# A change to a kernel

A Trainium2 kernel in raw Bass. Each change is traced through the code before it is run; then its result is given, and at the end why.

## The reference

~~~python
import numpy as np
import jax
import jax.numpy as jnp
def _softmax(x, axis=-1):
    return jax.nn.softmax(x, axis=axis)
def _gelu(x):
    return jax.nn.gelu(x, approximate=True)
def _silu(x):
    return jax.nn.silu(x)
def _sigmoid(x):
    return jax.nn.sigmoid(x)
def _layernorm(x, axis=-1, eps=1e-05):
    m = jnp.mean(x, axis=axis, keepdims=True)
    v = jnp.var(x, axis=axis, keepdims=True)
    return (x - m) / jnp.sqrt(v + eps)
def _scatter_add(tgt, idx, src, axis=0):
    return tgt.at[idx].add(src)
def _segment_sum(src, seg, n):
    return jax.ops.segment_sum(src, seg, n)
kernel_name = 'mk_prb_d1_jaxref_r8_dc11f1'
def setup_inputs(seed: int=0):
    np.random.seed(seed)
    _w = jnp.asarray
    def _L0_attn_setup():
        import jax, jax.numpy as jnp
        import numpy as np
        D_MODEL = 128
        SCALE = float(np.sqrt(D_MODEL))
        key = jax.random.key(seed)
        k1, k2, k3 = jax.random.split(key, 3)
        input_data = jax.random.normal(k1, (4, 256, D_MODEL), dtype=jnp.float32)
        qk = jax.random.normal(k2, (D_MODEL, D_MODEL), dtype=jnp.float32) / SCALE
        ov = jax.random.normal(k3, (D_MODEL, D_MODEL), dtype=jnp.float32) / SCALE
        return {'input_data': input_data, 'qk': qk, 'ov': ov}
    _L0_attn_in = _L0_attn_setup()
    def _L0_ffn_setup():
        import jax, jax.numpy as jnp
        import numpy as np
        B, S, D, F, E = (8, 128, 128, 512, 8)
        EPS = 1e-05
        key = jax.random.key(seed)
        ks = jax.random.split(key, 4)
        s = 0.02
        return {'input_features': jax.random.normal(ks[0], (B, S, D), jnp.float32), 'centroids': jax.random.normal(ks[1], (E, D), jnp.float32) * 0.1, 'ln_g': jnp.ones((E, D), jnp.float32), 'ln_b': jnp.zeros((E, D), jnp.float32), 'w1': jax.random.normal(ks[2], (E, D, F), jnp.float32) * s, 'b1': jnp.zeros((E, F), jnp.float32), 'w2': jax.random.normal(ks[3], (E, F, D), jnp.float32) * s, 'b2': jnp.zeros((E, D), jnp.float32)}
    _L0_ffn_in = _L0_ffn_setup()
    _d = {'L0_attn_input_data': _L0_attn_in['input_data'], 'L0_attn_qk': _L0_attn_in['qk'], 'L0_attn_ov': _L0_attn_in['ov'], 'L0_ffn_centroids': _L0_ffn_in['centroids'], 'L0_ffn_ln_g': _L0_ffn_in['ln_g'], 'L0_ffn_ln_b': _L0_ffn_in['ln_b'], 'L0_ffn_w1': _L0_ffn_in['w1'], 'L0_ffn_b1': _L0_ffn_in['b1'], 'L0_ffn_w2': _L0_ffn_in['w2'], 'L0_ffn_b2': _L0_ffn_in['b2']}
    _x0 = _d['L0_attn_input_data']
    _d['L0_attn_input_data'] = jax.random.normal(jax.random.fold_in(jax.random.key(seed), 1), (2, 2048, 128), dtype=_x0.dtype)
    del _x0
    return _d
def reference(L0_attn_input_data, L0_attn_qk, L0_attn_ov, L0_ffn_centroids, L0_ffn_ln_g, L0_ffn_ln_b, L0_ffn_w1, L0_ffn_b1, L0_ffn_w2, L0_ffn_b2):
    def _L0_attn_ref(input_data, qk, ov):
        import jax, jax.numpy as jnp
        import numpy as np
        D_MODEL = 128
        SCALE = float(np.sqrt(D_MODEL))
        S = input_data.shape[1]
        scores = jnp.einsum('bsd,de,bte->bst', input_data, qk, input_data) / SCALE
        causal = jnp.tril(jnp.ones((S, S), dtype=bool))
        scores = jnp.where(causal, scores, -jnp.inf)
        attn = jax.nn.softmax(scores, axis=-1)
        return jnp.einsum('bst,btd,de->bse', attn, input_data, ov)
    def _L0_ffn_ref(input_features, centroids, ln_g, ln_b, w1, b1, w2, b2):
        import jax, jax.numpy as jnp
        import numpy as np
        B, S, D, F, E = (8, 128, 128, 512, 8)
        EPS = 1e-05
        x = input_features.reshape(-1, D)
        aff = jax.lax.stop_gradient(x @ centroids.T)
        eid = jnp.argmax(aff, axis=-1)
        alpha = jax.nn.sigmoid(jnp.sum(x * centroids[eid], axis=-1, keepdims=True))
        mu = jnp.mean(x, axis=-1, keepdims=True)
        var = jnp.mean((x - mu) ** 2, axis=-1, keepdims=True)
        xn = (x - mu) * jax.lax.rsqrt(var + EPS)
        xln = xn * ln_g[eid] + ln_b[eid]
        onehot = jax.nn.one_hot(eid, E, dtype=x.dtype)
        ffn = jnp.zeros_like(x)
        for e in range(E):
            h = jax.nn.relu(xln @ w1[e] + b1[e])
            ffn = ffn + onehot[:, e:e + 1] * (h @ w2[e] + b2[e])
        out = x + alpha * ffn
        return out.reshape(input_features.shape)
    x = L0_attn_input_data
    xn = _layernorm(x, axis=-1)
    x = x + _L0_attn_ref(xn, L0_attn_qk, L0_attn_ov) + _L0_ffn_ref(xn, L0_ffn_centroids, L0_ffn_ln_g, L0_ffn_ln_b, L0_ffn_w1, L0_ffn_b1, L0_ffn_w2, L0_ffn_b2)
    return x
_drawn_inputs = setup_inputs
def setup_inputs(seed=0):
    import zlib
    import numpy as np
    out = dict(_drawn_inputs(seed))
    spreads = {'L0_ffn_ln_g': (1.0, 0.6),
     'L0_ffn_ln_b': (0.0, 2.0),
     'L0_ffn_b1': (0.0, 0.635),
     'L0_ffn_b2': (0.0, 0.1)}
    factors = {}
    for name, (base, spread) in spreads.items():
        noise = np.random.default_rng([zlib.crc32(name.encode()), seed]).standard_normal(out[name].shape)
        drawn = base * np.exp(spread * noise) if base else spread * noise
        out[name] = jnp.asarray(drawn.astype(out[name].dtype))
    for name, factor in factors.items():
        out[name] = (out[name] * factor).astype(out[name].dtype)
    return out
~~~

## The kernel

This version passes the check below. Parts that the changes do not touch are left out, as marked.

~~~python
import concourse.bass as bass
from concourse import mybir
from contextlib import ExitStack
F32 = mybir.dt.float32
F16 = mybir.dt.float16
BF16 = mybir.dt.bfloat16
I32 = mybir.dt.int32
U32 = mybir.dt.uint32
ALU = mybir.AluOpType
ACT = mybir.ActivationFunctionType
AX = mybir.AxisListType
P = 128
EPS = 1e-5
W_SCALE = 16.0
QK_SCALE = 64.0
SHIFT = 32.0
MASK = -1e30
LAST = P - 1
def flat(ap):
    return ap.rearrange("p a b -> p (a b)")
def build(nc, x, qk, ov, cent, ln_g, ln_b, w1, b1, w2, b2, sorted_x, sorted_y, out):
    B, S, D = x.shape
    E, _, F = w1.shape
    assert D == P
    N = B * S
    NT = N // P
# ... lines 27 to 32 stand in the diff
    FT = 2
    FW = FT * P
    NS = NT // FT + E
    UNITS = [GT * (g + 1) for g in range(BG)]
    STEPS = sum(UNITS)
    SCALE = float(D) ** -0.5
    x_t = x.rearrange("b (t p) d -> p (b t) d", p=P)
    out_t = out.rearrange("b (t p) d -> p (b t) d", p=P)
    with ExitStack() as ctx:
        def sb(name, shape, dt=F32):
            return ctx.enter_context(nc.sbuf_tensor(name, shape, dt))
        def sem(name):
            return ctx.enter_context(nc.semaphore(name))
        x_sb = sb("x_sb", [P, NT, P])
        xn = sb("xn", [P, NT, P])
        yg = xn
        xa_hi = sb("xa_hi", [P, NT, P], F16)
        xa_lo = sb("xa_lo", [P, NT, P], F16)
        x2 = sb("x2", [P, NT, 2 * P], F16)
        kT_hi = sb("kT_hi", [P, N], F16)
        kT_lo = sb("kT_lo", [P, N], F16)
        qT_hi = sb("qT_hi", [P, N], F16)
# ... lines 55 to 61 stand in the diff
        b2_sb = sb("b2_sb", [2, E * P])
        b2_hi = sb("b2_hi", [2, E * P], F16)
        b2_lo = sb("b2_lo", [2, E * P])
        b2_hl = sb("b2_hl", [2, E * P], F16)
# ... lines 66 to 79 left out
        onesf = sb("onesf", [P, P])
        ones16 = sb("ones16", [P, P], F16)
        upper = sb("upper", [P, P], F16)
# ... lines 83 to 89 left out
        aff = sb("aff", [P, NT, E])
        amax = sb("amax", [P, NT])
        eneg = sb("eneg", [P, NT])
        alpha = sb("alpha", [P, NT])
        hit = sb("hit", [P, NT, E])
        rank_w = sb("rank_w", [P, E])
        onehot = sb("onehot", [P, NT, E])
# ... lines 97 to 108 stand in the diff
        slot_hit = sb("slot_hit", [1, NS, E])
        tile_ef = sb("tile_ef", [1, NS])
        tile_e = sb("tile_e", [1, NS + 4], I32)
        zero = sb("zero", [P, 2 * P], F16)
        row_max = sb("row_max", [P, GT, BG])
# ... lines 114 to 120 left out
        xs_sb = sb("xs_sb", [P, 2, FT, 2 * P], F16)
        x2T = sb("x2T", [P, 2, 2 * FW], F16)
        h_hi = sb("h_hi", [P, 2, FC * FW], F16)
# ... lines 124 to 140 stand in the diff
        s_small = sem("s_small")
        s_smallc = sem("s_smallc")
        s_xa = sem("s_xa")
        s_basep = sem("s_basep")
        s_x2hi = sem("s_x2hi")
        s_xahi = sem("s_xahi")
        s_xalo = sem("s_xalo")
# ... lines 148 to 155 left out
        s_qlo = sem("s_qlo")
        s_affp = sem("s_affp")
        s_Ae = sem("s_Ae")
        s_w1p = sem("s_w1p")
# ... lines 160 to 163 left out
        s_cnt = sem("s_cnt")
        s_onehot = sem("s_onehot")
        s_pos = sem("s_pos")
        s_tile_e = sem("s_tile_e")
# ... lines 168 to 190 left out
        s_gath = sem("s_gath")
        s_sum = sem("s_sum")
        s_out = sem("s_out")
# ... lines 194 to 199 stand in the diff
        s_Aw = sem("s_Aw")
        s_amax = sem("s_amax")
        def tile(t, i, n=P):
            return flat(t[:, bass.ds(i, 1), :])
        def most(t, g):
            return t[:, bass.ds(g * GT, GT), 0:LAST]
        xn_g, hi_g, lo_g, x_g = (t[:].rearrange("p (g t) d -> p g (t d)", t=GT) for t in (xn, xa_hi, xa_lo, x_sb))
# ... lines 207 to 221 left out
        def of(t):
            return t.n if isinstance(t.reg, int) else t.reg + t.n
# ... lines 224 to 227 left out
        def ticks(eng, tick):
            for n in range(LAGS):
                tick(Tick(0, n))
            with eng.Fori(LAGS // 2, NG // 2) as r:
                for u in range(2):
# ... lines 233 to 248 stand in the diff
                             w2[e, :, :].rearrange("(c p) d -> p c d", p=P)).then_inc(s_wl[1][u], 16)
            sp.wait_ge(s_zero, 1)
            sp.dma_start(sorted_x.rearrange("(p a) d -> p a d", p=P),
                         zero[:, :].unsqueeze(1).broadcast_to([P, NS * FT, 2 * P])).then_inc(s_zeroed, 16)
            sp.wait_ge(s_scat, 16 * NT)
            src = sorted_x.rearrange("(k t p) d -> k p t d", p=P, t=FT)
            dst = sorted_y.rearrange("(k t p) d -> k p t d", p=P, t=FT)
            def block_of(t, k):
                return (t[bass.ds(k, 1), :, :, :]).rearrange("k p t d -> p (k t) d")
            def load_sorted(k, u):
                sp.dma_start(xs_sb[:, u, :, :], block_of(src, k)).then_inc(s_xs[u], 16)
# ... lines 260 to 275 left out
            for g in range(NG):
                if g < NG - 1:
                    sp.wait_ge(s_sum, g + 1)
                else:
                    sp.wait_ge(s_sum_last, 1)
                sp.dma_start(out_t[:, g * GT:(g + 1) * GT, :], x_sb[:, g * GT:(g + 1) * GT, :]).then_inc(s_out, 16)
            sp.wait_ge(s_out, 16 * NG)
        @block.gpsimd
        def _(pool):
            pool.memset(zero[:], 0.0).then_inc(s_zero, 1)
            pool.memset(onesf[:], 1.0).then_inc(s_const, 1)
            for dst, value in ((xa_hi[:, :, LAST:P], 1.0), (xa_lo[:, :, LAST:P], 0.0),
                               (x2[:, :, LAST:P], 1.0), (x2[:, :, 2 * P - 1:2 * P], 0.0)):
                pool.memset(dst, value).then_inc(s_const, 1)
# ... lines 290 to 301 stand in the diff
                               pattern=row, channel_multiplier=-1).then_inc(s_const, 1)
            pool.affine_select(out=ident16[:], in_=onesf[:], compare_op=ALU.is_equal, fill=0.0, base=0,
                               pattern=row, channel_multiplier=-1).then_inc(s_const, 1)
            pool.affine_select(out=upper[:], in_=onesf[:], compare_op=ALU.is_gt, fill=0.0, base=0,
                               pattern=row, channel_multiplier=-1).then_inc(s_const, 1)
            pool.affine_select(out=ones16[:], in_=onesf[:], compare_op=ALU.is_ge, fill=0.0, base=0,
                               pattern=row, channel_multiplier=0).then_inc(s_const, 1)
            pool.affine_select(out=mask_qk[:], in_=CT[:], compare_op=ALU.is_ge, fill=MASK, base=0,
# ... lines 310 to 323 stand in the diff
                if is_in(t):
                    pool.wait_ge(s_xa, of(t) + 1)
                    u = par(t)
                    if is_in(t - 2):
                        wait(pool, s_x2lo, of(t) - 1)
# ... lines 329 to 349 stand in the diff
                pool.indirect_dma_start(out=yg[:, i, :], out_offset=None, in_=sorted_y[:, :],
                                        in_offset=bass.IndirectOffsetOnAxis(
                                            ap=pos[:, i:i + 1], axis=0)).then_inc(s_gath, 16)
            pool.wait_ge(s_gath, 16 * NT)
            yg_g = yg[:].rearrange("p (g t) d -> p g (t d)", t=GT)
            with pool.Fori(0, NG - 1) as g:
                y = yg[:, bass.ds(g * GT, GT), :]
                pool.tensor_tensor(out=y, in0=y, in1=alpha[:, bass.ds(g * GT, GT)].unsqueeze(2).broadcast_to([P, GT, P]),
                                   op=ALU.mult).then_inc(s_yal, 1)
                pool.wait_ge(s_yal, g + 1)
# ... lines 360 to 367 stand in the diff
            def link(ins):
                chain[0] += 1
# ... lines 370 to 376 stand in the diff
                for t in range(h * H, (h + 1) * H):
                    v.bn_aggr(mv[:, t, :], stats[:, t, :]).then_inc(s_ag, 1)
                v.wait_ge(s_ag, (h + 1) * H)
            def variances(h):
                a = slice(h * H, (h + 1) * H)
                var = mv[:, a, 1:2].rearrange("p a b -> p (a b)")
                link(v.tensor_scalar(vs[:, 0, 0, a], var, EPS, None, ALU.add))
                link(v.reciprocal(nw[:, 0, 0, a], vs[:, 0, 0, a]))
                link(v.tensor_tensor(nw[:, 0, 1, a], nw[:, 0, 0, a], var, ALU.mult))
                v.tensor_scalar(vs[:, 0, 1, a], nw[:, 0, 1, a], EPS, None, ALU.add).then_inc(s_dve_roots, 1)
            def inverse_roots(h):
                a = slice(h * H, (h + 1) * H)
                v.wait_ge(s_actc, h + 1)
                v.wait_ge(s_dve_roots, h + 1)
                link(v.reciprocal(rs[:, :, a], vs[:, 1, :, a]))
                link(v.tensor_tensor(nw[:, 0, :, a], rs[:, :, a], rs[:, :, a], ALU.mult))
                link(v.tensor_tensor(nw[:, 1, :, a], nw[:, 0, :, a], vs[:, 0, :, a], ALU.mult))
                link(v.tensor_scalar(nw[:, 0, :, a], nw[:, 1, :, a], -0.5, 1.5, ALU.mult, ALU.add))
# ... lines 395 to 410 stand in the diff
                v.tensor_scalar(cent_hi[:], bank[4][:, 0:E], QK_SCALE, None, ALU.mult).then_inc(s_halves, 1)
                v.wait_ge(s_halves, 2)
                v.scalar_tensor_tensor(out=G_lo[:], in0=bank[3][:, 0:P], scalar=QK_SCALE, in1=G_hi[:],
# ... lines 414 to 419 stand in the diff
                    on = bass.ds(g * GT, GT)
                    to = xn[:, on, :]
                    v.tensor_tensor(to, x_sb[:, on, :], mv[:, on, 0:1].broadcast_to(grp), ALU.subtract).then_inc(s_centred, 1)
                    v.wait_ge(s_centred, g + 1)
# ... lines 424 to 431 stand in the diff
                if is_in(t - 2):
                    g = of(t - 2)
                    v.wait_ge(s_w1hi, g + 1)
                    v.scalar_tensor_tensor(out=tile(w1_hl, g)[:, F:2 * F], in0=bank[5 + par(t)][:], scalar=W_SCALE,
                                           in1=tile(w1_hl, g)[:, 0:F], op0=ALU.mult, op1=ALU.subtract).then_inc(s_w1lo, 1)
                if is_in(t):
                    g = of(t)
                    A = A_e[:, par(t), :]
                    v.tensor_scalar(A, CT[:], smallT[:, bass.ds(g + E, 1)], None, ALU.mult).then_inc(s_Aw, 1)
                    v.wait_ge(s_Aw, g + 1)
                    v.tensor_copy(A[:, LAST:P], smallT[:, bass.ds(g + 2 * E, 1)]).then_inc(s_Ae, 1)
                if is_in(t - 4):
                    g = of(t - 4)
                    v.wait_ge(s_qhi, g + 1)
                    v.scalar_tensor_tensor(out=cols(qT_lo, g), in0=bank[2 + par(t)][:], scalar=1.0 / QK_SCALE,
# ... lines 447 to 499 stand in the diff
                                bank[2 + par][:, 0:width], AX.X, ALU.max).then_inc(s_max, 1)
            def shift(b, g, units_done, nth):
                v.wait_ge(s_max, units_done)
# ... lines 503 to 507 left out
                v.tensor_scalar(neg_max[:, :, LAST], m, -1.0, SHIFT, ALU.mult, ALU.add).then_inc(s_neg, 1)
                v.wait_ge(s_negT, nth + 1)
                q = qT_hi[96:P, (b * BG + g) * GW:(b * BG + g + 1) * GW]
                v.tensor_tensor(q, q, bank[5][96:P, :], ALU.add).then_inc(s_shift, 1)
            def weights_low(n, par, off):
                v.wait_ge(s_exp, n + 1)
                wait(v, s_pvlo, n - 1)
                v.tensor_tensor(p_lo[:, par, off:GW], p_sb[:, par, off:GW], p_hi[:, par, off:GW],
                                ALU.subtract).then_inc(s_plo, 1)
            def attention(b):
                n0 = b * STEPS
# ... lines 519 to 524 stand in the diff
                    if g:
                        with v.Fori(0, g) as c:
                            for i in range(GT):
# ... lines 528 to 534 left out
                    if more:
                        for i in range(GT):
                            reduce_unit(u0 + (g + 1) * GT + i, i % 2, i, g + 1, (i + 1) * P)
                        u0 += GT * (g + 2)
                        shift(b, g + 1, u0, b * BG + g + 1)
# ... lines 540 to 545 stand in the diff
                        link(v.reciprocal(inv_den[:, f, :], o[:, :, P]))
                        for t in range(2):
                            dst = x_sb[:, (b * BG + g) * GT + f * 2 + t, :]
                            ins = v.scalar_tensor_tensor(out=dst, in0=o[:, t, 0:P], scalar=inv_den[:, f, t:t + 1], in1=dst,
                                                         op0=ALU.mult, op1=ALU.add)
                        ins.then_inc(s_att, 1)
            def ffn():
                def lows(k, u):
                    v.wait_ge(s_hhi, k + 1)
                    v.scalar_tensor_tensor(out=h_lo[:, u, :], in0=hidden_ps[u], scalar=0.0, in1=h_hi[:, u, :],
                                           op0=ALU.max, op1=ALU.subtract).then_inc(s_hlo, 1)
# ... lines 557 to 571 left out
            def last_group():
                v.wait_ge(s_gath, 16 * NT)
                v.wait_ge(s_att, 2 * NG)
                for i in range((NG - 1) * GT, NT):
# ... lines 576 to 583 stand in the diff
        @block.scalar
# ... lines 585 to 597 stand in the diff
                    a.wait_ge(s_xa, g + 1)
                    a.activation(most(xa_hi, g), most(xn, g), ACT.Copy).then_inc(s_xahi, 1)
# ... lines 600 to 605 stand in the diff
                    for half, to, s in ((0, kT_hi, s_khi), (1, kT_lo, s_klo)):
                        a.activation(cols(to, g), bank[par(t)][:].bitcast(F16)[:, half * GW:(half + 1) * GW],
                                     ACT.Copy).then_inc(s, 1)
                if is_in(t - 1):
                    g = of(t - 1)
                    a.wait_ge(s_w1p, g + 1)
                    a.activation(tile(w1_hl, g)[:, 0:F], bank[5 + par(t - 1)][:], ACT.Copy, scale=W_SCALE).then_inc(s_w1hi, 1)
                    a.wait_ge(s_x2f, g + 1)
                    a.activation(x2[:, bass.ds(g * GT, GT), 0:LAST], x2_f[:, par(t - 1), :, 0:LAST], ACT.Copy).then_inc(s_x2hi, 1)
                if is_in(t - 3):
                    g = of(t - 3)
# ... lines 617 to 626 stand in the diff
                wait(a, s_plo, n - 1)
                a.activation(p_hi[:, par, off:GW], bank[par][:, off:GW], ACT.Exp, scale=SCALE).then_inc(s_phi, 1)
                a.activation(p_sb[:, par, off:GW], bank[par][:, off:GW], ACT.Exp, scale=SCALE).then_inc(s_exp, 1)
            def attention(b):
                n0 = b * STEPS
                for g in range(BG):
                    if g:
# ... lines 634 to 639 stand in the diff
                    a.wait_ge(s_pvlo, n0)
                    if b * BG + g:
                        a.wait_ge(s_fin, 2 * (b * BG + g))
                    a.activation(oT[:], bank[4][:], ACT.Copy).then_inc(s_oT, 1)
            def ffn():
# ... lines 645 to 647 left out
                def rows(k, u):
# ... lines 649 to 651 left out
                    a.activation(y_sb[:, u, :], bank[4 + u][:, 0:FT * P], ACT.Copy,
                                 scale=1.0 / (W_SCALE * W_SCALE)).then_inc(s_ysb, 1)
# ... lines 654 to 659 left out
                        highs(r * 2 + (u + 1), 1 - u)
                        rows(r * 2 + u, u)
                highs(NS - 1, 1)
# ... lines 663 to 674 stand in the diff
            mm(bank[2][:, 0:P], CT[:], ov_sb[:], start=True, stop=True).then_inc(s_small, 1)
            pe.wait_ge(s_smallc, 4)
            mm(bank[4][:, 0:E], CT[:], smallT[:, 0:E], start=True, stop=True)
            mm(bank[3][:, 0:P], U_sb[:], CT[:], start=True, stop=True).then_inc(s_small, 1)
            pe.wait_ge(s_smallc, 6)
            def tick(t):
                if is_in(t - 3):
# ... lines 682 to 695 left out
                    m.then_inc(s_affp, 1)
                if is_in(t - 2):
                    g = of(t - 2)
                    pe.wait_ge(s_xalo, g + 1)
                    for half, x16 in enumerate((xa_hi, xa_lo)):
                        for i in range(GT):
                            c = half * GW + i * P
                            m = pe.transpose(bank[par(t)][:].bitcast(F16)[:, c:c + P], tile(x16, g * GT + i), ident16[:])
                    m.then_inc(s_kp, 1)
# ... lines 705 to 722 stand in the diff
                diag = width is not None
                w = width or GW
                dst = bank[2 + par][:, 0:w]
                first = mm(dst, qT_hi[:, q:q + P], kT_hi[:, bass.ds(c * GW + b * S, w)], start=True, stop=not diag)
                if diag:
                    mm(bank[2 + par][:, w - P:w], ident16[:], mask_qk[:], start=False, stop=True).then_inc(s_max_mm, 1)
# ... lines 729 to 731 left out
            def mmk(*args, **kw):
                pe_last[0] = pe.matmul(*args, **kw)
                return pe_last[0]
# ... lines 735 to 740 stand in the diff
                t.then_inc(s_negT, 1)
            def scores(n, b, g, par, j, off):
                wait(pe, s_exp, n - 1)
                q = slice((b * BG + g) * GW + off, (b * BG + g + 1) * GW)
                k = bass.ds(j * P + b * S, P) if not isinstance(j, int) else slice(b * S + j * P, b * S + (j + 1) * P)
                dst = bank[par][:, off:GW]
# ... lines 747 to 755 left out
            def weighted(n, b, g, par, j, off):
                first = isinstance(j, int) and j == 0
                if first:
                    wait(pe, s_oT, b * BG + g)
# ... lines 760 to 762 left out
                mm(to, rows(xa_lo, b, j), w, start=False, stop=False, skip_group_check=True).then_inc(s_pv, 1)
            def weighted_low(n, b, g, par, j, off):
                pe.wait_ge(s_plo, n + 1)
                last = isinstance(j, int) and j == g * GT + GT - 1
                mm(bank[4][:, off:GW], rows(xa_hi, b, j), p_lo[:, par, off:GW], start=False, stop=last,
                   skip_group_check=True).then_inc(s_pvlo, 1)
            def project(b, g):
                nth = b * BG + g
                pe.wait_ge(s_oT, nth + 1)
                if nth:
                    pe.wait_ge(s_att, 2 * nth)
                for f in range(2):
                    for t in range(2):
                        i = f * 2 + t
                        m = mm(bank[6 + f][:, t * (P + 1):(t + 1) * (P + 1)], oT[:, i * P:(i + 1) * P], ovC[:],
                               start=True, stop=True)
                    m.then_inc(s_fin, 1)
            def attention(b):
# ... lines 781 to 785 left out
                for g in range(BG):
                    more = g + 1 < BG
                    diag = g * GT
                    def step(c, i, first=False):
# ... lines 790 to 798 left out
                    pe.wait_ge(s_shift, b * BG + g + 1)
                    scores(n0, b, g, 0, 0, 0)
                    for i in range(GT - 1 if g else GT):
                        step(0, i, first=(i == 0))
                    if g > 1:
                        with pe.Fori(1, g) as c:
# ... lines 805 to 810 stand in the diff
                            step(g, i)
                    weighted_low(n0 + diag + GT - 1, b, g, 1, diag + GT - 1, (GT - 1) * P)
# ... lines 813 to 819 left out
            def ffn():
# ... lines 821 to 830 left out
                def hidden(k, u, e):
                    pe.wait_ge(s_x2T, k + 1)
                    wait(pe, s_hlo, k - 1)
                    for c in range(FC):
                        dst = hidden_ps[u][:, c * FW:(c + 1) * FW]
# ... lines 836 to 890 left out
def kernel(**inputs):
# ... lines 892 to 902 left out
    E = inputs['L0_ffn_w1'].shape[0]
# ... lines 904 to 910 left out
~~~

## The check

Each version is built for the chip and then run in the instruction-level simulator with its race detector on. The run must end, and the outputs must be finite and agree with the reference within bounds. A version can fail by a data race, a semaphore race, a deadlock, NaN or inf, wrong values, a read of memory that it has not written, or a refusal by the build. The simulator fills memory that was never written with NaN and refuses most reads of bytes that still belong to an earlier tile. The race detector takes semaphore waits and drains, with what follows from them, as order. Queue order serves between TensorE's matmuls and transposes, except in the row-tile case below; on another engine it does not order a compute instruction's write after an earlier compute instruction's read, whatever the distance. It also counts as data races, when nothing orders them, two engines on one PSUM bank and 32-partition quadrant, reads included; two matmuls from different row tiles of one tiling mode into one bank and quadrant; and two Pool instructions in which different Q7 cores both read or both write the same 16 partitions, the cores being counted from each operand's start partition. A wait on an engine's compute instruction covers its earlier compute instructions. Most reads of SBUF or PSUM bytes last written under another tensor's name are refused, padding included.

## Change 1, to the kernel above

~~~diff
--- before.py
+++ after.py
@@ -27,6 +27,7 @@
     GT = 4
     GW = GT * P
     NG = N // GW
+    NQ = 4
     BG = S // GW
     BT = S // P
     FC = F // P
@@ -55,7 +56,11 @@
         qT_lo = sb("qT_lo", [P, N], F16)
         w1_raw = sb("w1_raw", [P, 2, F])
         w2_raw = sb("w2_raw", [P, 2, F])
-        b1_raw = sb("b1_raw", [1, 2, F])
+        b1_sb = sb("b1_sb", [2 * E, F])
+        b1_hi = sb("b1_hi", [2 * E, F], F16)
+        b1_hl = sb("b1_hl", [2 * E, F], F16)
+        pick_b1 = sb("pick_b1", [2 * E, E, P], F16)
+        pick_wide = sb("pick_wide", [2 * E, E, P], F16)
         x2_f = sb("x2_f", [P, 2, GT, P])
         w1_hl = sb("w1_hl", [P, E, 2 * F], F16)
         w2_hl = sb("w2_hl", [P, E, 2 * F], F16)
@@ -97,12 +102,10 @@
         onehot16 = sb("onehot16", [P, NT, E], F16)
         cum = sb("cum", [P, 2, NT, E])
         below = sb("below", [P, NT, E])
-        cnt = sb("cnt", [P, E])
-        cnt_i = sb("cnt_i", [P, E], I32)
-        tiles_i = sb("tiles_i", [P, E], I32)
         tiles_f = sb("tiles_f", [P, E])
         tcum = sb("tcum", [P, 2, E])
         base = sb("base", [P, E])
+        base_rows = sb("base_rows", [P, E])
         posf = sb("posf", [P, NT])
         pos = sb("pos", [P, NT], U32)
         slot = sb("slot", [1, NS, E])
@@ -124,17 +127,16 @@
         h_lo = sb("h_lo", [P, 2, FC * FW], F16)
         y_sb = sb("y_sb", [P, 2, FT * P])
         row16 = sb("row16", [2, P], F16)
-        last_row = sb("last_row", [1, P])
         psum = ctx.enter_context(nc.psum_tensor("psum", [P, 8, 512], F32))
         bank = [psum[:, i, :] for i in range(8)]
-        s_xin = [sem(f"s_xin{i}") for i in range(2)]
+        s_xin = [sem(f"s_xin{i}") for i in range(NQ)]
         s_bn = sem("s_bn")
         s_ag = sem("s_ag")
         s_centred = sem("s_centred")
         s_x2f = sem("s_x2f")
         s_sum_last = sem("s_sum_last")
         s_win = sem("s_win")
-        s_wl = [[sem(f"s_wl{i}{u}") for u in range(2)] for i in range(3)]
+        s_wl = [[sem(f"s_wl{i}{u}") for u in range(2)] for i in range(2)]
         s_const = sem("s_const")
         s_dve = sem("s_dve")
         s_actc = sem("s_actc")
@@ -194,6 +196,13 @@
         s_yal = sem("s_yal")
         s_halves = sem("s_halves")
         s_b2hi = sem("s_b2hi")
+        s_b1hi = sem("s_b1hi")
+        s_b1 = sem("s_b1")
+        s_choose = sem("s_choose")
+        s_sort = sem("s_sort")
+        s_blocks = sem("s_blocks")
+        s_base = sem("s_base")
+        s_cntc = sem("s_cntc")
         s_b2 = sem("s_b2")
         s_dve_roots = sem("s_dve_roots")
         s_x2lo = sem("s_x2lo")
@@ -233,16 +242,69 @@
                     tick(Tick(r * 2, u))
             for n in range(NG, NG + LAGS + 1):
                 tick(Tick(0, n))
+        wide = [P, NT, E]
+        def linked(eng, s):
+            steps = [0]
+            def link(ins):
+                steps[0] += 1
+                ins.then_inc(s, 1)
+                eng.wait_ge(s, steps[0])
+            return link
+        def choose_experts(eng):
+            link = linked(eng, s_choose)
+            eng.wait_ge(s_affp, NG)
+            link(eng.tensor_copy(flat(aff[:]), bank[7][:, 0:NT * E]))
+            eng.tensor_reduce(amax[:], aff[:], AX.X, ALU.max).then_inc(s_amax, 1)
+            eng.wait_ge(s_amax, 1)
+            link(eng.tensor_tensor(hit[:], aff[:], amax[:, :].unsqueeze(2).broadcast_to(wide), ALU.is_equal))
+            link(eng.tensor_tensor(hit[:], hit[:], rank_w[:, :].unsqueeze(1).broadcast_to(wide), ALU.mult))
+            link(eng.tensor_reduce(posf[:], hit[:], AX.X, ALU.max))
+            link(eng.tensor_tensor(onehot[:], hit[:], posf[:, :].unsqueeze(2).broadcast_to(wide), ALU.is_equal))
+            eng.tensor_copy(onehot16[:], onehot[:]).then_inc(s_onehot, 1)
+        def block_experts(eng):
+            eng.wait_ge(s_base, 1)
+            link = linked(eng, s_blocks)
+            link(eng.tensor_tensor(slot_hit[:], slot[:], base[0:1, :].unsqueeze(1).broadcast_to([1, NS, E]), ALU.is_ge))
+            link(eng.tensor_reduce(tile_ef[:], slot_hit[:], AX.X, ALU.add))
+            eng.tensor_scalar(tile_e[:, 0:NS], tile_ef[:], -1.0, None, ALU.add).then_inc(s_tile_e, 1)
+        def place_tokens(eng):
+            link = linked(eng, s_sort)
+            eng.wait_ge(s_cntc, 2)
+            src, step = 0, 1
+            while step < NT:
+                link(eng.tensor_copy(cum[:, 1 - src, 0:step, :], cum[:, src, 0:step, :]))
+                link(eng.tensor_tensor(cum[:, 1 - src, step:, :], cum[:, src, step:, :], cum[:, src, 0:NT - step, :], ALU.add))
+                src, step = 1 - src, 2 * step
+            link(eng.tensor_tensor(below[:, 1:, :], below[:, 1:, :], cum[:, src, 0:NT - 1, :], ALU.add))
+            link(eng.tensor_scalar(tiles_f[:], cum[:, src, NT - 1, :], 1.0 / FW, 0.5 - 0.5 / FW, ALU.mult, ALU.add))
+            link(eng.tensor_scalar(tiles_f[:], tiles_f[:], 2.0 ** 23, None, ALU.add))
+            link(eng.tensor_scalar(tiles_f[:], tiles_f[:], 2.0 ** 23, None, ALU.subtract))
+            link(eng.tensor_copy(tcum[:, 0, :], tiles_f[:]))
+            src, step = 0, 1
+            while step < E:
+                link(eng.tensor_copy(tcum[:, 1 - src, 0:step], tcum[:, src, 0:step]))
+                link(eng.tensor_tensor(tcum[:, 1 - src, step:], tcum[:, src, step:], tcum[:, src, 0:E - step], ALU.add))
+                src, step = 1 - src, 2 * step
+            link(eng.tensor_tensor(base[:], tcum[:, src, :], tiles_f[:], ALU.subtract))
+            eng.sem_inc(s_base, 1)
+            link(eng.tensor_scalar(base_rows[:], base[:], float(FW), None, ALU.mult))
+            link(eng.tensor_tensor(below[:], below[:], base_rows[:, :].unsqueeze(1).broadcast_to(wide), ALU.add))
+            link(eng.tensor_tensor(below[:], below[:], onehot[:], ALU.mult))
+            n = E // 2
+            while n:
+                dst = below[:, :, 0:n] if n > 1 else posf[:].unsqueeze(2)
+                link(eng.tensor_tensor(out=dst, in0=below[:, :, 0:n], in1=below[:, :, n:2 * n], op=ALU.add))
+                n //= 2
+            link(eng.tensor_copy(pos[:], posf[:]))
         block = ctx.enter_context(nc.Block())
         @block.sync
         def _(sp):
             for g in range(NG):
-                sp.dma_start(x_sb[:, g * GT:(g + 1) * GT, :], x_t[:, g * GT:(g + 1) * GT, :]).then_inc(s_xin[g * 2 // NG], 16)
+                sp.dma_start(x_sb[:, g * GT:(g + 1) * GT, :], x_t[:, g * GT:(g + 1) * GT, :]).then_inc(s_xin[g * NQ // NG], 16)
             for e in range(E):
                 u = e % 2
                 wait(sp, s_w1p, e - 1)
                 sp.dma_start(w1_raw[:, u, :], w1[e, :, :]).then_inc(s_wl[0][u], 16)
-                sp.dma_start(b1_raw[:, u, :], b1[e:e + 1, :]).then_inc(s_wl[2][u], 16)
                 wait(sp, s_w2hi, e - 1)
                 wait(sp, s_w2lo, e - 1)
                 sp.dma_start(w2_raw[:, u, :].rearrange("p (c d) -> p c d", d=P),
@@ -290,12 +352,13 @@
             pool.memset(CT[:], 0.0).then_inc(s_const, 1)
             pool.memset(neg_max[:], 0.0).then_inc(s_const, 1)
             pool.memset(row16[:], W_SCALE).then_inc(s_const, 1)
+            pool.memset(pick_wide[:], 0.0).then_inc(s_const, 1)
             pool.memset(tile_e[:], 0).then_inc(s_const, 1)
             pool.iota(rank_w[:], pattern=[[-1, E]], base=E, channel_multiplier=0,
                       allow_small_or_imprecise_dtypes=True).then_inc(s_const, 1)
             pool.iota(slot[:], pattern=[[1, NS], [0, E]], base=0, channel_multiplier=0,
                       allow_small_or_imprecise_dtypes=True).then_inc(s_const, 1)
-            n = 11
+            n = 12
             pool.wait_ge(s_const, n)
             row = [[1, P]]
             pool.affine_select(out=ident[:], in_=onesf[:], compare_op=ALU.is_equal, fill=0.0, base=0,
@@ -310,14 +373,18 @@
                                pattern=[[-1, P]], channel_multiplier=1).then_inc(s_const, 1)
             pool.affine_select(out=mask_kq[:], in_=CT[:], compare_op=ALU.is_ge, fill=MASK, base=0,
                                pattern=row, channel_multiplier=-1).then_inc(s_const, 1)
-            pool.affine_select(out=last_row[:], in_=onesf[0:1, :], compare_op=ALU.is_ge, fill=0.0, base=-LAST,
-                               pattern=row, channel_multiplier=0).then_inc(s_const, 1)
+            pool.affine_select(out=pick_wide[:], in_=pick_wide[:], compare_op=ALU.not_equal, fill=1.0 / W_SCALE, base=0,
+                               pattern=[[-1, E], [0, P]], channel_multiplier=1).then_inc(s_const, 1)
             n += 7
             pool.wait_ge(s_const, n)
             pool.affine_select(out=CT[:], in_=ident[:], compare_op=ALU.is_gt, fill=-1.0, base=LAST,
                                pattern=[[0, P]], channel_multiplier=-1).then_inc(s_const, 1)
-            n += 1
+            pool.affine_select(out=pick_wide[:], in_=pick_wide[:], compare_op=ALU.not_equal, fill=1.0 / W_SCALE, base=-E,
+                               pattern=[[-1, E], [0, P]], channel_multiplier=1).then_inc(s_const, 1)
+            n += 2
             pool.wait_ge(s_const, n)
+            pool.affine_select(out=pick_b1[:], in_=pick_wide[:], compare_op=ALU.is_ge, fill=0.0, base=-LAST,
+                               pattern=[[0, E], [1, P]], channel_multiplier=0).then_inc(s_const, 1)
             pool.affine_select(out=CT[:], in_=CT[:], compare_op=ALU.is_gt, fill=0.0, base=LAST,
                                pattern=[[-1, P]], channel_multiplier=0).then_inc(s_const, 1)
             def tick(t):
@@ -329,21 +396,28 @@
                     r2 = rs[:, 1, bass.ds(of(t) * GT, GT)].unsqueeze(2).broadcast_to([P, GT, P])
                     pool.tensor_tensor(out=x2_f[:, u, :, :],
                                        in0=xn[:, bass.ds(of(t) * GT, GT), :], in1=r2, op=ALU.mult).then_inc(s_x2f, 1)
-                    pool.tensor_tensor(out=tile(x_g, of(t), GW), in0=tile(x_g, of(t), GW), in1=tile(xn_g, of(t), GW),
-                                       op=ALU.add).then_inc(s_basep, 1)
                 if is_in(t - 1):
                     g = of(t - 1)
+                    pool.wait_ge(s_xahi, g + 1)
+                    pool.tensor_tensor(out=most(xa_lo, g), in0=most(xn, g), in1=most(xa_hi, g),
+                                       op=ALU.subtract).then_inc(s_xalo, 1)
                     pool.wait_ge(s_x2hi, g + 1)
                     to = x2[:, bass.ds(g * GT, GT), :]
                     pool.tensor_tensor(out=to[:, :, P:2 * P - 1], in0=x2_f[:, 1 - par(t), :, 0:LAST],
                                        in1=to[:, :, 0:LAST], op=ALU.subtract).then_inc(s_x2lo, 1)
             ticks(pool, tick)
+            def base(b):
+                with pool.Fori(b * BG, (b + 1) * BG) as g:
+                    pool.tensor_tensor(out=tile(x_g, g, GW), in0=tile(x_g, g, GW), in1=tile(xn_g, g, GW),
+                                       op=ALU.add).then_inc(s_basep, 1)
+            base(0)
+            place_tokens(pool)
             pool.wait_ge(s_x2lo, NG)
             pool.wait_ge(s_zeroed, 16)
-            pool.wait_ge(s_pos, 1)
             for i in range(NT):
                 pool.indirect_dma_start(out=sorted_x[:, :], out_offset=bass.IndirectOffsetOnAxis(
                     ap=pos[:, i:i + 1], axis=0), in_=x2[:, i, :], in_offset=None).then_inc(s_scat, 16)
+            base(1)
             for u in range(2):
                 pool.wait_ge(s_yst[u], 16 * NS // 2)
             for i in range(NT):
@@ -360,8 +434,9 @@
                 pool.wait_ge(s_att, g * 2 + 2)
                 pool.tensor_tensor(out=tile(x_g, g, GW), in0=tile(x_g, g, GW), in1=tile(yg_g, g, GW),
                                    op=ALU.add).then_inc(s_sum, 1)
-        N_CONST = 20
-        H = NT // 2
+        N_CONST = 23
+        N_SMALL = 9
+        H = NT // NQ
         @block.vector
         def _(v):
             chain = [0]
@@ -370,7 +445,7 @@
                 ins.then_inc(s_dve, 1)
                 v.wait_ge(s_dve, chain[0])
             def statistics(h):
-                v.wait_ge(s_xin[h], 16 * NG // 2)
+                v.wait_ge(s_xin[h], 16 * NG // NQ)
                 for t in range(h * H, (h + 1) * H):
                     v.bn_stats(stats[:, t, :], x_sb[:, t, :]).then_inc(s_bn, 1)
                 v.wait_ge(s_bn, (h + 1) * H)
@@ -395,16 +470,13 @@
                 link(v.tensor_tensor(rs[:, :, a], rs[:, :, a], nw[:, 0, :, a], ALU.mult))
             statistics(0)
             variances(0)
-            statistics(1)
-            variances(1)
-            inverse_roots(0)
-            inverse_roots(1)
             v.wait_ge(s_const, N_CONST)
             v.wait_ge(s_small, 1)
             v.tensor_copy(smallT[:], bank[0][:, 0:24]).then_inc(s_smallc, 1)
             v.tensor_copy(U_sb[:], bank[1][:, 0:P]).then_inc(s_smallc, 1)
             v.tensor_copy(ovC[:, 0:P], bank[2][:, 0:P]).then_inc(s_smallc, 1)
             v.tensor_copy(ovC[:, P:P + 1], ident[:, LAST:P]).then_inc(s_smallc, 1)
+            inverse_roots(0)
             def folded():
                 v.wait_ge(s_small, 2)
                 v.tensor_scalar(G_hi[:], bank[3][:, 0:P], QK_SCALE, None, ALU.mult).then_inc(s_halves, 1)
@@ -414,6 +486,11 @@
                                        op0=ALU.mult, op1=ALU.subtract).then_inc(s_smallc, 1)
                 v.scalar_tensor_tensor(out=cent_lo[:], in0=bank[4][:, 0:E], scalar=QK_SCALE, in1=cent_hi[:],
                                        op0=ALU.mult, op1=ALU.subtract).then_inc(s_smallc, 1)
+            def b1_halves():
+                v.wait_ge(s_b1hi, 1)
+                link(v.scalar_tensor_tensor(out=b1_hl[:], in0=b1_sb[:], scalar=W_SCALE, in1=b1_hi[:],
+                                            op0=ALU.mult, op1=ALU.subtract))
+                v.tensor_copy(b1_hl[0:E, :], b1_hi[0:E, :]).then_inc(s_b1, 1)
             def tick(t):
                 if is_in(t):
                     g, grp = of(t), [P, GT, P]
@@ -424,8 +501,6 @@
                     v.tensor_tensor(to, to, rs[:, 0, on].unsqueeze(2).broadcast_to(grp), ALU.mult).then_inc(s_xa, 1)
                 if is_in(t - 1):
                     g = of(t - 1)
-                    v.wait_ge(s_xahi, g + 1)
-                    v.tensor_tensor(most(xa_lo, g), most(xn, g), most(xa_hi, g), ALU.subtract).then_inc(s_xalo, 1)
                     v.wait_ge(s_w2hi, g + 1)
                     v.scalar_tensor_tensor(out=tile(w2_hl, g)[:, F:2 * F], in0=w2_raw[:, par(t - 1), :], scalar=W_SCALE,
                                            in1=tile(w2_hl, g)[:, 0:F], op0=ALU.mult, op1=ALU.subtract).then_inc(s_w2lo, 1)
@@ -447,53 +522,19 @@
                                            in1=cols(qT_hi, g), op0=ALU.mult, op1=ALU.subtract).then_inc(s_qlo, 1)
                 if isinstance(t.reg, int) and t.n == 0:
                     folded()
+                    b1_halves()
+                if isinstance(t.reg, int) and t.n < NQ:
+                    if t.n:
+                        inverse_roots(t.n)
+                    if t.n + 1 < NQ:
+                        statistics(t.n + 1)
+                        variances(t.n + 1)
             ticks(v, tick)
             v.wait_ge(s_b2hi, 1)
             link(v.scalar_tensor_tensor(out=b2_lo[:], in0=b2_sb[:], scalar=W_SCALE, in1=b2_hi[:],
                                         op0=ALU.mult, op1=ALU.subtract))
             link(v.tensor_copy(b2_hl[:], b2_lo[:]))
             v.tensor_copy(b2_hl[0:1, :], b2_hi[0:1, :]).then_inc(s_b2, 1)
-            v.wait_ge(s_affp, NG)
-            link(v.tensor_copy(flat(aff[:]), bank[7][:, 0:NT * E]))
-            v.tensor_reduce(amax[:], aff[:], AX.X, ALU.max).then_inc(s_amax, 1)
-            v.wait_ge(s_amax, 1)
-            wide = [P, NT, E]
-            link(v.tensor_tensor(hit[:], aff[:], amax[:, :].unsqueeze(2).broadcast_to(wide), ALU.is_equal))
-            link(v.tensor_tensor(hit[:], hit[:], rank_w[:, :].unsqueeze(1).broadcast_to(wide), ALU.mult))
-            link(v.tensor_reduce(posf[:], hit[:], AX.X, ALU.max))
-            link(v.tensor_tensor(onehot[:], hit[:], posf[:, :].unsqueeze(2).broadcast_to(wide), ALU.is_equal))
-            v.tensor_copy(onehot16[:], onehot[:]).then_inc(s_onehot, 1)
-            v.wait_ge(s_cnt, 1)
-            link(v.tensor_copy(flat(cum[:, 0, :, :]), bank[6][:, 0:NT * E]))
-            link(v.tensor_copy(below[:], bank[5][:, 0:NT * E].rearrange("p (t e) -> p t e", e=E)))
-            src, step = 0, 1
-            while step < NT:
-                v.tensor_copy(cum[:, 1 - src, 0:step, :], cum[:, src, 0:step, :])
-                link(v.tensor_tensor(cum[:, 1 - src, step:, :], cum[:, src, step:, :], cum[:, src, 0:NT - step, :], ALU.add))
-                src, step = 1 - src, 2 * step
-            link(v.tensor_scalar(cnt_i[:], cum[:, src, NT - 1, :], float(FW - 1), None, ALU.add))
-            link(v.tensor_tensor(below[:, 1:, :], below[:, 1:, :], cum[:, src, 0:NT - 1, :], ALU.add))
-            link(v.tensor_scalar(tiles_i[:], cnt_i[:], FW.bit_length() - 1, None, ALU.arith_shift_right))
-            link(v.tensor_copy(tcum[:, 0, :], tiles_i[:]))
-            link(v.tensor_copy(tiles_f[:], tiles_i[:]))
-            src, step = 0, 1
-            while step < E:
-                v.tensor_copy(tcum[:, 1 - src, 0:step], tcum[:, src, 0:step])
-                link(v.tensor_tensor(tcum[:, 1 - src, step:], tcum[:, src, step:], tcum[:, src, 0:E - step], ALU.add))
-                src, step = 1 - src, 2 * step
-            link(v.tensor_tensor(base[:], tcum[:, src, :], tiles_f[:], ALU.subtract))
-            link(v.tensor_tensor(slot_hit[:], slot[:], base[0:1, :].unsqueeze(1).broadcast_to([1, NS, E]), ALU.is_ge))
-            link(v.tensor_reduce(tile_ef[:], slot_hit[:], AX.X, ALU.add))
-            v.tensor_scalar(tile_e[:, 0:NS], tile_ef[:], -1.0, None, ALU.add).then_inc(s_tile_e, 1)
-            link(v.tensor_scalar(base[:], base[:], float(FW), None, ALU.mult))
-            link(v.tensor_tensor(below[:], below[:], base[:, :].unsqueeze(1).broadcast_to(wide), ALU.add))
-            link(v.tensor_tensor(below[:], below[:], onehot[:], ALU.mult))
-            link(v.tensor_reduce(posf[:], below[:], AX.X, ALU.add))
-            link(v.tensor_copy(pos[:], posf[:]))
-            v.sem_inc(s_pos, 1)
-            v.wait_ge(s_actc, 3)
-            link(v.tensor_scalar(eneg[:], eneg[:], 1.0, None, ALU.add))
-            link(v.reciprocal(alpha[:], eneg[:]))
             def reduce_unit(n, par, i, c, width, wait_extra=None):
                 v.wait_ge(s_max_mm, n + 1)
                 v.tensor_reduce(row_max[:, i, c:c + 1] if isinstance(c, int) else row_max[:, i, bass.ds(c, 1)],
@@ -519,6 +560,8 @@
                 for i in range(GT):
                     reduce_unit(n0 + i, i % 2, i, 0, (i + 1) * P)
                 shift(b, 0, n0 + GT, b * BG)
+                if b == 0:
+                    choose_experts(v)
                 u0 = n0 + GT
                 for g in range(BG):
                     more = g + 1 < BG
@@ -540,6 +583,7 @@
                     n0 += GT * (g + 1)
                     for f in range(2):
                         n = (b * BG + g) * 2 + f
+                        v.wait_ge(s_basep, b * BG + g + 1)
                         v.wait_ge(s_fin, n + 1)
                         o = bank[6 + f][:, 0:2 * (P + 1)].rearrange("p (t d) -> p t d", t=2)
                         wait(v, s_att, n - 1)
@@ -576,8 +620,11 @@
                     ins = v.scalar_tensor_tensor(out=x_sb[:, i, :], in0=yg[:, i, :], scalar=alpha[:, i:i + 1],
                                                  in1=x_sb[:, i, :], op0=ALU.mult, op1=ALU.add)
                 ins.then_inc(s_sum_last, 1)
-            v.wait_ge(s_basep, NG)
             attention(0)
+            block_experts(v)
+            v.wait_ge(s_actc, NQ + 1)
+            link(v.tensor_scalar(eneg[:], eneg[:], 1.0, None, ALU.add))
+            link(v.reciprocal(alpha[:], eneg[:]))
             ffn()
             attention(1)
             last_group()
@@ -585,13 +632,17 @@
         def _(a):
             for dst, src in ((small[0:8, :], cent), (small[8:16, :], ln_g), (small[16:24, :], ln_b),
                              (qk_sb[:], qk), (ov_sb[:], ov),
+                             (b1_sb[0:E, :], b1), (b1_sb[E:2 * E, :], b1),
                              (b2_sb[0:1, :], b2.rearrange("(o e) f -> o (e f)", o=1)),
                              (b2_sb[1:2, :], b2.rearrange("(o e) f -> o (e f)", o=1))):
                 a.dma_start(dst, src).then_inc(s_win, 16)
-            for h in range(2):
+            def roots(h):
                 t = slice(h * H, (h + 1) * H)
                 a.wait_ge(s_dve_roots, h + 1)
                 a.activation(vs[:, 1, :, t], vs[:, 0, :, t], ACT.Sqrt).then_inc(s_actc, 1)
+            roots(0)
+            a.wait_ge(s_win, 16 * N_SMALL)
+            a.activation(b1_hi[:], b1_sb[:], ACT.Copy, scale=W_SCALE).then_inc(s_b1hi, 1)
             def tick(t):
                 if is_in(t):
                     g = of(t)
@@ -600,6 +651,8 @@
                     u = par(t)
                     a.wait_ge(s_wl[1][u], (g - u) * 8 + 16)
                     a.activation(tile(w2_hl, g)[:, 0:F], w2_raw[:, u, :], ACT.Copy, scale=W_SCALE).then_inc(s_w2hi, 1)
+                if isinstance(t.reg, int) and t.n + 1 < NQ:
+                    roots(t.n + 1)
                 if is_in(t - 2):
                     g = of(t - 2)
                     a.wait_ge(s_kp, g + 1)
@@ -617,10 +670,11 @@
                     a.wait_ge(s_qp, g + 1)
                     a.activation(cols(qT_hi, g), bank[2 + par(t - 3)][:], ACT.Copy, scale=1.0 / QK_SCALE).then_inc(s_qhi, 1)
             ticks(a, tick)
-            a.wait_ge(s_win, 16 * 7)
             a.activation(b2_hi[:], b2_sb[:], ACT.Copy, scale=W_SCALE).then_inc(s_b2hi, 1)
-            a.wait_ge(s_amax, 1)
-            a.activation(eneg[:], amax[:], ACT.Exp, scale=-1.0 / QK_SCALE).then_inc(s_actc, 1)
+            def counts():
+                a.wait_ge(s_cnt, 1)
+                a.activation(flat(cum[:, 0, :, :]), bank[5][:, NT * E:2 * NT * E], ACT.Copy).then_inc(s_cntc, 1)
+                a.activation(flat(below[:]), bank[5][:, 0:NT * E], ACT.Copy).then_inc(s_cntc, 1)
             def exp_step(n, par, off):
                 a.wait_ge(s_sc, n + 1)
                 wait(a, s_pv, n - 1)
@@ -634,6 +688,8 @@
                         with a.Fori(0, g) as c:
                             for i in range(GT):
                                 exp_step(c * GT + (n0 + i), i % 2, 0)
+                    if b == 0 and g == 1:
+                        counts()
                     for i in range(GT):
                         exp_step(n0 + g * GT + i, i % 2, i * P)
                     n0 += GT * (g + 1)
@@ -663,12 +719,14 @@
                 rows(NS - 2, 0)
                 rows(NS - 1, 1)
             attention(0)
+            a.wait_ge(s_amax, 1)
+            a.activation(eneg[:], amax[:], ACT.Exp, scale=-1.0 / QK_SCALE).then_inc(s_actc, 1)
             ffn()
             attention(1)
         @block.tensor
         def _(pe):
             pe.wait_ge(s_const, N_CONST)
-            pe.wait_ge(s_win, 16 * 7)
+            pe.wait_ge(s_win, 16 * N_SMALL)
             mm = pe.matmul
             pe.transpose(bank[0][:, 0:24], small[:], ident[0:24, 0:24])
             mm(bank[1][:, 0:P], qk_sb[:], CT[:], start=True, stop=True)
@@ -705,18 +763,19 @@
                 if is_in(t):
                     g, u = of(t), par(t)
                     pe.wait_ge(s_Ae, g + 1)
+                    pe.wait_ge(s_b1, 1)
                     pe.wait_ge(s_wl[0][u], (g - u) * 8 + 16)
-                    pe.wait_ge(s_wl[2][u], (g - u) * 8 + 16)
                     if is_in(t - 2):
                         pe.wait_ge(s_w1lo, g - 1)
                     mm(bank[5 + u][:], A_e[:, u, :], w1_raw[:, u, :], start=True, stop=False)
-                    mm(bank[5 + u][:], last_row[:], b1_raw[:, u, :], start=False, stop=True).then_inc(s_w1p, 1)
+                    mm(bank[5 + u][:], tile(pick_b1, g), b1_hl[:], start=False, stop=True).then_inc(s_w1p, 1)
             ticks(pe, tick)
             pe.wait_ge(s_w1lo, E)
-            pe.wait_ge(s_onehot, 1)
-            oh = onehot16[:].rearrange("p t e -> p (t e)")
-            mm(bank[5][:, 0:NT * E], upper[:], oh, start=True, stop=True)
-            mm(bank[6][:, 0:NT * E], ones16[:], oh, start=True, stop=True).then_inc(s_cnt, 1)
+            def counts():
+                pe.wait_ge(s_onehot, 1)
+                oh = flat(onehot16[:])
+                mm(bank[5][:, 0:NT * E], upper[:], oh, start=True, stop=True)
+                mm(bank[5][:, NT * E:2 * NT * E], ones16[:], oh, start=True, stop=True).then_inc(s_cnt, 1)
             def max_unit(n, b, g, par, i, c, width):
                 wait(pe, s_max, n - 1)
                 q = (b * BG + g) * GW + i * P
@@ -735,6 +794,8 @@
             mm = mmk
             def shift(b, g):
                 nth = b * BG + g
+                if nth == 2:
+                    pe.wait_ge(s_cntc, 2)
                 pe.wait_ge(s_neg, nth + 1)
                 for i in range(GT):
                     t = mm(bank[5][:, i * P:(i + 1) * P], neg_max[:, i, :], ident16[:], start=True, stop=True)
@@ -805,6 +866,8 @@
                             step(c - 1, GT - 1)
                             for i in range(GT - 1):
                                 step(c, i)
+                    if b == 0 and g == 1:
+                        counts()
                     if g:
                         step(g - 1, GT - 1)
                         for i in range(GT):
~~~

### Trace

**1. The diff, hunk by hunk.**
Constants: B=2, S=2048, N=4096, NT=32, NG=8, BG=4, E=8, FW=256, NS=24, and the new NQ=4.
- Buffers: `b1_raw`, `last_row`, `cnt`, `cnt_i` and `tiles_i` go. `b1_sb`, `b1_hi`, `b1_hl`, `pick_b1`, `pick_wide` and `base_rows` come.
- Semaphores: `s_xin` gets four entries and `s_wl` loses a row. `s_b1hi`, `s_b1`, `s_choose`, `s_sort`, `s_blocks`, `s_base` and `s_cntc` are new.
- Expert choice moves into Vector's `attention(0)`. Sorting goes to Pool, and block choice goes to Vector after `attention(0)`.
- Sync: x loads signal four semaphores, and the b1 loads go.
- Pool: pick constants are added. `xa_lo` is computed here. The x+xn sum leaves the tick for `base(0)` and `base(1)`, and the wait on `s_pos` goes.
- Vector: statistics run in quarters, `b1_halves` is new, and `s_basep` waits by group, one in each half `f`, replace `v.wait_ge(s_basep, NG)`.
- Scalar: roots run in quarters, `b1_hi` and `counts()` are new, and `eneg` is later.
- Tensor: the b1 product uses `pick_b1`, counts go to bank 5 in attention, and the third shift waits on `s_cntc`.

**2. Constants.**
The first Pool wait goes from 11 to 12 with one more memset. Seven selects follow (the pick one replaces `last_row`) for 19, then two for 21, then `pick_b1` and `CT` for 23. That equals `N_CONST = 23`. The `pick_wide` selects are separated by `pool.wait_ge(s_const, n)`. Row p holds 1/16 in block e for p=e and p=8+e, and `pick_b1` keeps only column 127. Correct.

**3. b1.**
The small loads number 5+2+2 = 9, equal to `N_SMALL`. `b1_hi` = f16(16·b1) on 16 rows. `b1_hl` first takes the low part on all rows, `link` waits, and then rows 0:8 take the high part before `s_b1`. Tensor waits for `s_b1` before the K=16 product, which gives (hi+lo)/16 = b1 in row 127. Both operands are f16 of 16 partitions starting at 0. The values are right.

**4. Quarters: does the pipeline stall?**
Each `s_xin` entry gets two DMAs, so 32, and `16 * NG // NQ` = 32. One quarter is 8 tiles, or 2 groups.
- Vector runs `inverse_roots(0)` before the ticks. At the end of tick 0 it runs quarter 1's statistics and variances, and at the end of tick 1 `inverse_roots(1)`. Group 2 is first used in tick 2.
- Tick 3 ends with `inverse_roots(3)`, before group 6.
- Scalar's `roots(n+1)` in tick n waits for `s_dve_roots` n+2, raised at the end of Vector's tick n.
- In tick n Vector waits on Scalar only for `s_w2hi` (group n-1), `s_w1hi` (n-2) and `s_qhi` (n-4), all issued by Scalar in tick n-1.

No cycle shows in the printed lines. `LAGS` is left out, but `is_in(t - 4)` fits four prologue ticks.

**5. `xa_lo` on Pool.**
It waits `s_xahi` g+1 and had waited `s_xa` in the previous tick. Tensor waits `s_xalo`. All operands are SBUF. Pool's `s_x2hi` wait for the group comes after this instruction, so Tensor's transposes of that group are not held by it. Closed.

**6. Expert choice after `shift(0,0)`: may `project(0,0)` overwrite bank 7 first?**
The copy from bank 7 is linked before Vector's next `reduce_unit`. The PE `step` lines and those around `project` are left out. The printed `wait(pe, s_max, n - 1)` in `max_unit`, together with the wait on `s_neg` in `shift`, ties later PE work to Vector work that follows this copy. No printed line exposes a conflict.

**7. Counts in bank 5.**
At g=1 Tensor has waited `s_shift` ≥ 2, so Vector has finished reading the second shift. The two matmuls write columns 0:256 and 256:512, each one complete group, so clearing written bits destroys no data (the Trainium skill's PSUM page: bits, not data). Scalar reads after `s_cnt`. The third shift has `pe.wait_ge(s_cntc, 2)`. Scalar stops for `s_cnt` after exps 0..3, whose scores come before `counts()` on Tensor through `scores` and steps 0..2. No deadlock.

**8. `place_tokens` values and legality.**
Block count: c/256+0.498046875, rounded by adding 2^23. c=0 gives 0, 1 gives 1, 256 gives 1, 257 gives 2: a correct ceiling. The prefix loops run with steps 1,2,4,8,16 over NT and 1,2,4 over E, every step linked. The halving takes n=4, 2, 1, the last into `posf`. Pool touches SBUF only, because Scalar evacuated the counts. Every operand starts at partition 0.
`base` is not rewritten after `s_base`, since the scaled copy is `base_rows`, so Vector's `block_experts` reads stable bytes. The earlier Vector read of `posf` is ordered through `s_onehot`, `s_cnt` and `s_cntc`. Closed.

**9. `s_actc` and alpha.**
Four roots, then `eneg` makes 5, equal to `NQ + 1`. `eneg` waits `s_amax`. Consistent.

**10. The moved sum: writes of `x_sb`.**
`base(0)` raises `s_basep` to 1..4 and `base(1)` to 5..8. Vector's output step waits `b * BG + g + 1` before using `x_sb`, so 1..4 in `attention(0)` and 5..8 in `attention(1)`. Pool's final sums wait on `s_att`. The `x_sb` side is ordered.

**11. The moved sum: reads of `xn`.**
`yg = xn` is one tensor. After `base(1)`, which reads `tile(xn_g, g, GW)` for g=4..7 (tiles 16..31), Pool runs only `pool.wait_ge(s_yst[u], 16 * NS // 2)` for u=0,1. It then issues 32 `indirect_dma_start(out=yg[:, i, :], ...)`. For i=16..31 the DMA writes bytes `base(1)` reads. What orders those reads before the write?
- Pool never waits on `s_basep`.
- `s_yst` comes from sync's stores of the expert results. They rest on `ffn` on Tensor, Scalar and Vector, on `s_scat`, and on `base`/`tile_e`.
- Vector before `ffn()` has run `attention(0)`, whose highest wait is `s_basep` ≥ 4, so it covers `base(0)` only. The wait for 5 is in `attention(1)`, after `ffn()`.
- `s_scat` comes from scatters issued before `base(1)`, and `s_base` and `s_sort` are earlier too.

The removed `v.wait_ge(s_basep, NG)` stood before `attention(0)` and carried all eight sums through `ffn` and `s_yst` to the gathers. The replacement does not. Only Pool queue order remains, and the check does not take it for a write after an earlier read. The skill's GPSIMD page also says that completion of one Pool instruction does not hold back the next without a semaphore wait.

**12. Correction sought for step 11.**
Could a left-out line close it? Pool's lines from `base(1)` to the gathers are printed whole. Parts of `ffn` are left out, but a `s_basep` wait there would have had no purpose before the change, and the diff adds none. The `Fori` exit shows no drain. For tiles 0..15 the order holds through `s_basep` 4, so only the second half is exposed.

**13. Space.**
Growth is 8192+32 bytes minus about 4.6 KiB, roughly 3.4 KiB per partition. The total cannot be formed from the printed lines, and the large tensors leave room.

**14. Weighing.**
Arithmetic, counts and new handshakes hold. The fault is the unordered pair: `base(1)` reading `xn` tiles 16..31 against the gather DMAs writing `yg`. It is present on every schedule as a missing order, even though the reads normally finish much earlier. The values would probably be right, so a data race report is the forecast. The lesser doubt is a left-out wait or an order credited to the loop exit.

Verdict before the run: it fails with a data race (chance of passing: 14 in 100).

### Result

The version produced NaN or inf.

~~~text
NonfiniteError: qT_hi has 8128 nonfinite elements, 12.40234375%
~~~

## Trying a fix

The message names `qT_hi`: 8128 nonfinite elements at 12.40234375% give a checked block of 65536, which is 128 by 512, the size of Scalar's `qT_hi` copy from bank 2 or 3. 8128 is 128*127/2, the strict triangle of one causal mask of -1e30, which overflows float16. So Tensor's `max_unit`, which adds `mask_qk` into `bank[2 + par]`, likely overwrote a late projection before Scalar copied it. Previously `pe.wait_ge(s_onehot, 1)` after `ticks(pe, tick)` followed all of Vector's ticks. Moving it into `counts()` leaves only `pe.wait_ge(s_w1lo, E)`, which covers no last copy. Both readers must finish: waiting there for `s_qlo` at `NG` covers Vector's read and, through `s_qhi`, Scalar's. The removed `s_basep` wait likewise leaves `base(1)` unordered before the gathers into `yg`; Pool needs that wait.

~~~diff
--- before.py
+++ after.py
@@ -419,4 +419,5 @@
                     ap=pos[:, i:i + 1], axis=0), in_=x2[:, i, :], in_offset=None).then_inc(s_scat, 16)
             base(1)
+            pool.wait_ge(s_basep, NG)
             for u in range(2):
                 pool.wait_ge(s_yst[u], 16 * NS // 2)
@@ -772,4 +773,5 @@
             ticks(pe, tick)
             pe.wait_ge(s_w1lo, E)
+            pe.wait_ge(s_qlo, NG)
             def counts():
                 pe.wait_ge(s_onehot, 1)
~~~

`s_qlo` ends at 8, one per group, and Vector's ticks need nothing that Tensor issues afterwards, so the wait cannot deadlock and no maximum can reach banks 2 and 3 early. `s_basep` also ends at 8, raised by Pool before its wait, which closes `xn` against `yg`. No space is added. The remaining doubt is an order for bank 7 or the sort that rests on left-out lines; it weighs moderately against passing. Chance of passing: 82 in 100.

The patched version passed the check.

The run confirms that both waits together let the version finish with agreeing outputs and no reported race; it was not run on a chip. The `s_qlo` wait cures the overwrite. That the first `max_unit` calls had no other wait for these copies rests on left-out lines of Tensor's `attention`; the failing and the passing run agree with it. The Pool wait supplies the order missing in step 11, but no run tested that hunk alone. In exchange, the first maxima can no longer overlap the last projection copies, and Pool waits for its own sums. The moves of the change remain.

## Why change 1 failed

The deciding rule is the Trainium skill's, on its PSUM page: accesses by different engines are guarded with semaphores by bank and quadrant. In the passing kernel the wait for `s_onehot` protected banks 2 and 3 only indirectly, since Vector raised it after its `qT_lo` steps, which wait for `s_qhi`. A chip could be harmed too, by overwritten data or a collision error.

The trace in hindsight. No step visited the place. Step 7 examined `counts()` at its new position, but never asked what its first line, `pe.wait_ge(s_onehot, 1)`, had ordered in the old one. Step 14's "new handshakes hold" therefore had no basis for banks 2 and 3, and its "The values would probably be right" was false. Step 4's "only" leaves out Vector's waits on Scalar for `s_actc` and, in tick 0, `s_b1hi`; Scalar issues both before its own tick n, so the conclusion stands.

Step 6 leaned on "the wait on `s_neg` in `shift`". The first `s_neg` is raised before `choose_experts(v)` copies bank 7, so it orders nothing there, but the second is raised after the copy, and Tensor's `shift(0,1)` waits for it before `project(0,0)`. Another printed chain orders it too. Scores wait for `s_shift`, which Vector raises just before `choose_experts(v)`, so the first `weights_low`, with its wait for `s_exp`, can only come after the copy. Its `s_plo` leads through `s_pvlo` and `s_oT` to `project`. The conclusion holds for that reason too.

The pair of steps 11 and 12, `base(1)` reading `xn` against the gathers into `yg`, is a separate missing order by the printed lines. The failing run reported something else, and the patched version does not have it. Ranking it first assumed that no earlier fault existed.

To carry over. When a wait is moved later on an engine, list every buffer and PSUM bank that the engine writes or reads between the old and new positions, and find which remaining wait covers each earlier conflicting access by another engine or a DMA. Do this even when the wait's own semaphore concerns other data.
